# A change to a kernel

A Trainium2 kernel in raw Bass. Each change is traced through the code before it is run; then its result is given, and at the end why.

## The inputs

From the reference program:

~~~python
kernel_name = 'mk_prb_d1_jaxref_r8_b80a78'
~~~

The reference program's inputs, by name, type and shape:

~~~text
L0_attn_x: float32 [2, 2048, 128]
L0_attn_W_spin: float32 [128, 128]
L0_attn_b_spin: float32 [128]
L0_attn_W_global: float32 [128, 128]
L0_attn_W_J: float32 [128, 128]
L0_attn_beta: float32 [1]
L0_ffn_Wg: float32 [16, 128]
L0_ffn_bg: float32 [16]
L0_ffn_Wgu: float32 [16, 128, 256]
L0_ffn_bgu: float32 [16, 256]
L0_ffn_Wd: float32 [16, 128, 128]
L0_ffn_bd: float32 [16, 128]
~~~

## The kernel

This version passes the check below. Parts that the changes do not touch are left out, as marked.

~~~python
from contextlib import ExitStack
import concourse.bass as bass
from concourse import mybir
F32 = mybir.dt.float32
F32R = mybir.dt.float32r
BF16 = mybir.dt.bfloat16
U32 = mybir.dt.uint32
I32 = mybir.dt.int32
ALU = mybir.AluOpType
ACT = mybir.ActivationFunctionType
AX = mybir.AxisListType
P = 128
# ... lines 13 to 15 left out
def build(nc, x, W_spin, b_spin, W_global, W_J, beta, Wg, bg, Wgu, bgu, Wd, bd, out):
    NB, N, D = x.shape
    NE, _, F2 = Wgu.shape
    F = F2 // 2
    assert D == P and F == P and N % 512 == 0
    TB = N // P
    NT = NB * TB
    CB = TB // 4
    NCH = NT // 4
    NP = TB // 2
    NSLOT_TILES = 2 * NT + NE
    NG = NSLOT_TILES // 4
    WC = F2 + D
# ... lines 29 to 33 left out
    slots_x = nc.dram_tensor("slots_x", [NSLOT_TILES * P, D], F32, kind="Internal").ap()
    slots_y = nc.dram_tensor("slots_y", [NSLOT_TILES * P, D], F32, kind="Internal").ap()
    part = nc.dram_tensor("part", [P, TB, D], F32, kind="Internal").ap()
    bias_parts = nc.dram_tensor("bias_parts", [2, NE, WC], F32, kind="Internal").ap()
    slots_x_v = slots_x.rearrange("(s p) d -> p s d", p=P)
    slots_y_v = slots_y.rearrange("(s p) d -> p s d", p=P)
    with ExitStack() as ctx:
        def sb(name, shape, dt=F32):
            return ctx.enter_context(nc.sbuf_tensor(name, shape, dt))
        def ps(name, shape):
            return ctx.enter_context(nc.psum_tensor(name, shape, F32))
        def sem(name):
            return ctx.enter_context(nc.semaphore(name))
        xn = sb("xn", [P, NT, D])
        sTh, sTl = sb("sTh", [P, N], F32R), sb("sTl", [P, N], F32R)
        sh, sl = sb("sh", [P, TB, D], F32R), sb("sl", [P, TB, D], F32R)
        prob = sb("prob", [P, 2, N])
# ... lines 51 to 58 stand in the diff
        th = sb("th", [P, 512])
        xy = sb("xy", [P, 4, 4, D])
        sg = sb("sg", [P, 2, D])
        xb = sb("xb", [P, 2, D])
        rb = sb("rb", [P, 2, D])
        ident = sb("ident", [P, P])
# ... lines 65 to 68 left out
        wspTh, wspTl = sb("wspTh", [P, P], F32R), sb("wspTl", [P, P], F32R)
# ... lines 70 to 80 left out
        mx4 = sb("mx4", [P, 2, 4])
        nmax = sb("nmax", [P, 2])
        dn = sb("dn", [P, NT, 4])
        den = sb("den", [P, 2])
        rden = sb("rden", [P, 2])
# ... lines 86 to 93 stand in the diff
        rev, j128 = sgf[:, 6 * NE:7 * NE], sgf[:, 7 * NE:7 * NE + NT]
        stats = sgf[:, 7 * NE + NT:7 * NE + NT + 6 * TB].rearrange("p (t s) -> p t s", s=6)
        wgu_st = prob[:].rearrange("p a n -> p (a n)").rearrange("p (e f) -> p e f", e=NE)
        wd_st = xy[:].rearrange("p a b d -> p (a b d)").rearrange("p (e f) -> p e f", e=NE)
        w4_st = gu_sb[:, 0].rearrange("p a n -> p (a n)")[:, 0:4 * P].rearrange("p (a n) -> p a n", a=4)
        b_st = gu_sb[0:NE, 1].rearrange("p a n -> p (a n)")[:, 0:WC]
        b_ad = th[0:NE, 0:WC]
        S = ps("S", [P, 4, 512])
        T = ps("T", [P, 2, 512])
        O = ps("O", [P, 512])
        M = ps("M", [P, 512])
# ... lines 105 to 109 left out
        rstd_in, rstd_mid = sem("rstd_in"), sem("rstd_mid")
        xn_ready = sem("xn_ready")
        wt_turned, wt_hi, wt_done = sem("wt_turned"), sem("wt_hi"), sem("wt_done")
        t_fill, t_hi, t_lo = sem("t_fill"), sem("t_hi"), sem("t_lo")
        m_fill, m_hi, m_lo = sem("m_fill"), sem("m_hi"), sem("m_lo")
        xT_used = sem("xT_used")
# ... lines 116 to 121 stand in the diff
        wb_clear, b_out, b_in = sem("wb_clear"), sem("b_out"), sem("b_in")
        score_done = sem("score_done")
        max4 = sem("max4")
        max_ready = sem("max_ready")
        exp_done = sem("exp_done")
        pv_done, oT_ready, back_done = sem("pv_done"), sem("oT_ready"), sem("back_done")
# ... lines 128 to 134 left out
        xg_in = [sem("xg_in0"), sem("xg_in1")]
        y_out = [sem("y_out0"), sem("y_out1")]
        gu_done, gate_ready, up_ready, au_ready = sem("gu_done"), sem("gate_ready"), sem("up_ready"), sem("au_ready")
        th_ready, ga_ready, y_done, y_ready = sem("th_ready"), sem("ga_ready"), sem("y_done"), sem("y_ready")
        T_PRO = [0, 0]
        n = NCH + CB
        T_ATT = [n, 0]
        n += 4 * TB
        T_MOE = n
        n += 2 * NG
        T_PRO[1] = n
        n += 2 * CB
        T_ATT[1] = n
        M_PRO = [0, CB + NP]
        M_ATT = [CB, CB + NP + CB]
# ... lines 150 to 155 left out
        def _(sp):
            with nc.allow_non_contiguous_dma(reason="small vectors"):
                for b in range(NB):
                    sp.dma_start(xn[:, b * TB:(b + 1) * TB], x_v[b]).then_inc(ld_x[b], 16)
                    if b == 0:
# ... lines 161 to 168 left out
                        sp.dma_start(b_st[:, F2:WC], bd).then_inc(ld_b, 16)
                sp.dma_start(wd_st, Wd.rearrange("e k n -> k e n")).then_inc(ld_d, 16)
                sp.dma_start(wgu_st, Wgu.rearrange("e k n -> k e n")).then_inc(ld_gu, 16)
                sp.wait_ge(consts, 2)
                sp.dma_start(
# ... lines 174 to 182 stand in the diff
                sp.wait_ge(zeroed, 16)
                for k in range(NP):
# ... lines 185 to 187 left out
                    sp.wait_ge(fin_ready, k + 1)
                    sp.dma_start(part[:, 2 * k:2 * k + 2], xb[:]).then_inc(xb_out, 16)
# ... lines 190 to 199 stand in the diff
                    if k:
                        sp.wait_ge(rb_out, k * 16)
# ... lines 202 to 209 left out
        def _(pool):
# ... lines 211 to 232 left out
            def sg_step(g):
# ... lines 234 to 236 left out
                if k == 0:
                    pool.wait_ge(t_lo, T_PRO[g // NP] + (NCH + CB if g == 0 else 2 * CB))
                    pool.wait_ge(g_ready, g // NP + 1)
                nc.gpsimd.tensor_tensor(sg[:], sh[:, 2 * k:2 * k + 2].bitcast(F32), sl[:, 2 * k:2 * k + 2].bitcast(F32),
# ... lines 241 to 246 stand in the diff
                for t in range(per * k, per * k + per):
                    for c in range(2):
                        pool.indirect_dma_start(slots_x, bass.IndirectOffsetOnAxis(ap=posu[:, c, t:t + 1], axis=0),
                                                xn[:, t], None).then_inc(scat, 16)
# ... lines 251 to 258 stand in the diff
                sg_step(NP + k)
                for side, (g_sem, t0) in enumerate(((gat_a, 2 * k), (gat_b, TB + 2 * k))):
# ... lines 261 to 269 left out
        def _(pe):
            def three(o, ah, al, bh, bl, start=True, stop=True):
                nc.tensor.matmul(o, ah, bh, start=start, stop=False)
                nc.tensor.matmul(o, ah, bl, start=False, stop=False)
                return nc.tensor.matmul(o, al, bh, start=False, stop=stop)
            def t_free(n):
                if not isinstance(n, int) or n >= 2:
                    pe.wait_ge(t_lo, n - 1)
            def turn(n, tile, parity, ready=None):
                t_free(n)
                for a in range(4):
                    m = nc.tensor.transpose(T[:, parity, a * P:(a + 1) * P], tile(a), ident[:])
                m.then_inc(t_fill, 1)
            pe.wait_ge(consts, 9)
            pe.wait_ge(ld_w, 112)
            for a in range(3):
# ... lines 286 to 306 stand in the diff
                    t_free(n)
                    pe.wait_ge(m_lo, M_PRO[b] + c + 1)
                    for a in range(4):
                        o = T[:, n % 2, a * P:(a + 1) * P]
# ... lines 311 to 313 left out
            def global_row(b):
                pe.wait_ge(mean_ready, b + 1)
                nc.tensor.matmul(O[:, 0:D], mean_bc, wglT[:], start=True, stop=True).then_inc(g_done, 1)
            mean_bc = oT[:, 0:P]
            s_rows(0, NCH)
            global_row(0)
            pe.wait_ge(oh_ready, 1)
# ... lines 321 to 350 stand in the diff
                pe.wait_ge(oT_ready, g + 1)
                nc.tensor.transpose(O[:, 2 * P:3 * P], oT[:, 0:P], ident[:])
                nc.tensor.transpose(O[:, 3 * P:4 * P], oT[:, P:2 * P], ident[:]).then_inc(back_done, 1)
            def attention(b):
                q0, g0, n0, m0 = b * TB, b * NP, T_ATT[b], M_ATT[b]
                energy(b, 0, m0)
                pe.wait_ge(m_lo, m0 + 1)
                pe.wait_ge(g_ready, b + 1)
                if b == 0:
# ... lines 360 to 450 stand in the diff
        @block.scalar
        def _(act):
            def hi(n, parity, dst, src=None):
                act.wait_ge(t_fill, n + 1)
                nc.scalar.activation(dst, T[:, parity].rearrange("p (a b) -> p a b", a=4), ACT.Copy).then_inc(t_hi, 1)
# ... lines 456 to 460 left out
            nc.scalar.activation(wspTh[:], S[:, 0, 0:P], ACT.Copy).then_inc(wt_hi, 1)
            nc.scalar.activation(wjTh[:], S[:, 0, P:2 * P], ACT.Copy).then_inc(wt_hi, 1)
            nc.scalar.activation(wglT[:], S[:, 0, 2 * P:3 * P], ACT.Copy).then_inc(wt_hi, 1)
            nc.scalar.activation(wgTh[:], S[:, 0, 3 * P:3 * P + NE], ACT.Copy).then_inc(wt_hi, 1)
            def spin_hi(b, c):
# ... lines 466 to 486 stand in the diff
                if c == 5:
                    act.wait_ge(ld_gu, 16)
                    for s in range(2):
                        nc.scalar.activation(wh[:, :, s * F:(s + 1) * F],
                                             wgu_st.rearrange("p e (f s) -> p s e f", s=2)[:, s], ACT.Copy).then_inc(w_hi, 1)
            for c in range(CB):
                hi(NCH + c, c % 2, sh[:, 4 * c:4 * c + 4])
            act.wait_ge(g_done, 1)
            nc.scalar.activation(gb[:], O[:, 0:D], ACT.Copy).then_inc(g_ready, 1)
            act.wait_ge(dlt, 1)
            nc.scalar.activation(mk[:, 5], mk[:, 4], ACT.Exp).then_inc(exp_dlt, 1)
            def energy_hi(m, scores_seen):
# ... lines 499 to 514 stand in the diff
            def tanh_step(g):
                act.wait_ge(pre_ready, g + 1)
                nc.scalar.activation(sg[:], sg[:], ACT.Tanh, scale=betac[:]).then_inc(tanh_ready, 1)
            def attention(b):
                q0, g0, n0, m0 = b * TB, b * NP, T_ATT[b], M_ATT[b]
                if b == 0:
# ... lines 521 to 550 stand in the diff
                    act.wait_ge(ga_ready, g)
                nc.scalar.activation(th[:], gu_sb[:, u, 0], ACT.Tanh, scale=ALPHA / 2).then_inc(th_ready, 1)
            def y_copy(g, u, stored):
                act.wait_ge(y_done, g + 1)
                if not (isinstance(stored, int) and stored == 0):
                    act.wait_ge(y_out[u], stored)
                nc.scalar.activation(xy[:, 2 + u], (O, M)[u][:].rearrange("p (a d) -> p a d", a=4),
                                     ACT.Copy).then_inc(y_ready, 1)
            act.wait_ge(routed, 1)
# ... lines 560 to 589 stand in the diff
                hi(T_PRO[1] + CB + c, c % 2, sh[:, 4 * c:4 * c + 4])
            act.wait_ge(g_done, 2)
            nc.scalar.activation(gb[:], O[:, 0:D], ACT.Copy).then_inc(g_ready, 1)
            attention(1)
        @block.vector
        def _(dve):
            v = nc.vector
            count = [0]
            def link(ins):
                count[0] += 1
                ins.then_inc(dchain, 1)
                dve.wait_ge(dchain, count[0])
            def lo(n, parity, dst, high):
                dve.wait_ge(t_hi, n + 1)
                v.tensor_tensor(dst, T[:, parity].rearrange("p (a b) -> p a b", a=4), high.bitcast(F32),
                                ALU.subtract).then_inc(t_lo, 1)
# ... lines 606 to 615 left out
            def normalise(b):
                dve.wait_ge(ld_x[b], 16)
                for t in range(TB):
                    ins = v.bn_stats(stats[:, t], xn[:, b * TB + t])
                link(ins)
                for t in range(TB):
                    ins = v.bn_aggr(mv[:, t], stats[:, t])
                ins.then_inc(rstd_in, 1)
                dve.wait_ge(rstd_mid, b + 1)
                link(v.reciprocal(rstd[:], rstd[:]))
                for t in range(TB):
                    ins = v.tensor_scalar(xn[:, b * TB + t], xn[:, b * TB + t], mv[:, t, 0:1], rstd[:, t:t + 1],
                                          ALU.subtract, ALU.mult)
                    if t % 4 == 3:
                        ins.then_inc(xn_ready, 1)
# ... lines 631 to 633 left out
            v.tensor_tensor(wjTl[:], S[:, 0, P:2 * P], wjTh[:].bitcast(F32), ALU.subtract)
            v.tensor_tensor(wgTl[:], S[:, 0, 3 * P:3 * P + NE], wgTh[:].bitcast(F32), ALU.subtract).then_inc(wt_done, 1)
            dve.wait_ge(ld_b, 32)
            bt = b_st[:, 0:F2].rearrange("p (f s) -> p s f", s=2)
# ... lines 638 to 661 stand in the diff
            dve.wait_ge(w_hi, 3)
            for s in range(2):
                v.tensor_tensor(wl[:, :, s * F:(s + 1) * F], wgu_st.rearrange("p e (f s) -> p s e f", s=2)[:, s],
                                wh[:, :, s * F:(s + 1) * F].bitcast(F32), ALU.subtract).then_inc(w_lo, 1)
            sh3 = [P, NT, NE]
# ... lines 667 to 681 stand in the diff
                link(v.tensor_tensor(KEY, src, bc(mk[:, 2 * c], sh3, 2), ALU.is_equal))
                link(v.tensor_tensor(KEY, KEY, bc(rev, sh3, 1), ALU.mult))
                link(v.tensor_reduce(mk[:, 2 * c + 1], KEY, AX.X, ALU.max))
                link(v.tensor_tensor(oh, KEY, bc(mk[:, 2 * c + 1], sh3, 2), ALU.is_equal))
# ... lines 686 to 699 left out
            flat = [P, NE, NT]
# ... lines 701 to 703 left out
            link(v.tensor_tensor_scan(INC, MASKE, TOT, 0.0, ALU.mult, ALU.add))
            link(v.tensor_copy(small[:, 0], INCE[:, :, NT - 1]))
            KE = KEY.rearrange("p t e -> p (t e)").rearrange("p (e t) -> p e t", e=NE)
# ... lines 707 to 714 stand in the diff
            link(v.tensor_tensor(A, S[:, 0].rearrange("p (t e) -> p t e", t=NT), INCE.rearrange("p e t -> p t e"), ALU.add))
# ... lines 716 to 742 stand in the diff
                dve.wait_ge(den_ready, 2 * g + 1)
                v.reciprocal(rden[:], den[:]).then_inc(den_ready, 1)
# ... lines 745 to 747 left out
                for a in range(2):
                    ins = v.scalar_tensor_tensor(out=sg[:, a], in0=O[:, (2 + a) * P:(3 + a) * P], scalar=rden[:, a:a + 1],
                                                 in1=sg[:, a], op0=ALU.mult, op1=ALU.add)
                ins.then_inc(pre_ready, 1)
            def add_experts(dst, side, t, k, half_base, done):
                for c in range(2):
                    for a in range(2):
                        ins = v.scalar_tensor_tensor(out=dst[:, a], in0=xy[:, side, 2 * a + c],
# ... lines 756 to 761 left out
            def base(b, i):
# ... lines 763 to 768 left out
                dve.wait_ge(gat_b, 64 * (i + 1))
                add_experts(xb, 1, 2 * i + TB, i, 1, base_ready)
# ... lines 771 to 789 stand in the diff
            def gate_up(g, u):
                dve.wait_ge(gu_done, g + 1)
                t3 = S[:, 2 * u:2 * u + 2].rearrange("p b (a s f) -> p (b a) s f", a=2, s=2)
# ... lines 793 to 825 stand in the diff
            mean_step(1)
            for c in range(CB):
                lo(T_PRO[1] + CB + c, c % 2, sl[:, 4 * c:4 * c + 4], sh[:, 4 * c:4 * c + 4])
# ... lines 829 to 847 left out
~~~

## The check

Each version is built for the chip and then run in the instruction-level simulator with its race detector on. The run must end, and the outputs must be finite and agree with the reference within bounds. A version can fail by a data race, a semaphore race, a deadlock, NaN or inf, wrong values, a read of memory that it has not written, or a refusal by the build. The simulator fills memory that was never written with NaN and refuses most reads of bytes that still belong to an earlier tile.

## Change 1, to the kernel above

~~~diff
--- before.py
+++ after.py
@@ -51,8 +51,6 @@
         pTh, pTl = sb("pTh", [P, TB, 2 * P], F32R), sb("pTl", [P, TB, 2 * P], F32R)
         wh, wl = sb("wh", [P, NE, WC], F32R), sb("wl", [P, NE, WC], F32R)
         wb = sb("wb", [P, NE, WC], F32R)
-        xTh, xTl = sb("xTh", [P, 4, P], F32R), sb("xTl", [P, 4, P], F32R)
-        gTh, gTl = sb("gTh", [P, 4, P], F32R), sb("gTl", [P, 4, P], F32R)
         eTh, eTl = sb("eTh", [P, 2 * P], F32R), sb("eTl", [P, 2 * P], F32R)
         oT = sb("oT", [P, 2 * P])
         gu_sb = sb("gu_sb", [P, 2, 2, 512])
@@ -86,8 +84,16 @@
         iot = sb("iot", [P, NSLOT_TILES], I32)
         w12 = sb("w12", [P, 2, NT])
         posu = sb("posu", [P, 2, NT], U32)
-        eidf, iotf = oT[0:1, 0:NSLOT_TILES], oT[0:1, NSLOT_TILES:2 * NSLOT_TILES]
+        lst = sb("lst", [1, 3, NSLOT_TILES])
+        eidf, etmp, iotf = (lst[:, k] for k in range(3))
+        ends = sb("ends", [P, NE])
         eid = sb("eid", [1, NSLOT_TILES], I32)
+        pTh_flat, pTl_flat = (w[:].rearrange("p a b -> p (a b)") for w in (pTh, pTl))
+        def part_slot(k):
+            return tuple(w[:, 512 * k:512 * k + 512].rearrange("p (a b) -> p a b", a=4) for w in (pTh_flat, pTl_flat))
+        xT = [part_slot(0), part_slot(1)]
+        gT = [part_slot(2), part_slot(3)]
+        b_hl = tuple(w[0:NE, 2048:2048 + WC] for w in (pTh_flat, pTl_flat))
         mk = rb[:].rearrange("p a b -> p (a b)").rearrange("p (k t) -> p k t", t=NT)
         sgf = sg[:].rearrange("p a b -> p (a b)")
         small = sgf[:, 0:6 * NE].rearrange("p (k e) -> p k e", e=NE)
@@ -116,6 +122,7 @@
         log_done = sem("log_done")
         mean_ready, g_done, g_ready = sem("mean_ready"), sem("g_done"), sem("g_ready")
         dlt, exp_dlt = sem("dlt"), sem("exp_dlt")
+        echain, eid_ready = sem("echain"), sem("eid_ready")
         oh_ready, rank_done, routed = sem("oh_ready"), sem("rank_done"), sem("routed")
         w_hi, w_lo = sem("w_hi"), sem("w_lo")
         b_adj, b_hi, b_lo = sem("b_adj"), sem("b_hi"), sem("b_lo")
@@ -174,9 +181,9 @@
                     slots_x.rearrange("(p r) d -> p (r d)", p=P).rearrange("p (a n) -> p a n", n=2 * D),
                     bc(xb[:].rearrange("p a d -> p (a d)"), [P, NSLOT_TILES // 2, 2 * D], 1)).then_inc(zeroed, 16)
                 sp.wait_ge(b_hi, 1)
-                sp.dma_start(bias_parts[0], pTh[0:NE].rearrange("p a b -> p (a b)")[:, 0:WC].bitcast(F32)).then_inc(b_out, 16)
+                sp.dma_start(bias_parts[0], b_hl[0].bitcast(F32)).then_inc(b_out, 16)
                 sp.wait_ge(b_lo, 1)
-                sp.dma_start(bias_parts[1], pTl[0:NE].rearrange("p a b -> p (a b)")[:, 0:WC].bitcast(F32)).then_inc(b_out, 16)
+                sp.dma_start(bias_parts[1], b_hl[1].bitcast(F32)).then_inc(b_out, 16)
                 sp.wait_ge(b_out, 32)
                 sp.wait_ge(wb_clear, 1)
                 sp.dma_start(wb[0:2].bitcast(F32), bias_parts).then_inc(b_in, 16)
@@ -190,10 +197,13 @@
                 sp.wait_ge(scat, 16 * 2 * NT)
                 for u in range(2):
                     sp.dma_start(xy[:, u], slots_x_v[:, 4 * u:4 * u + 4]).then_inc(xg_in[u], 16)
-                for j in range(NG // 2 - 1):
-                    for u in range(2):
-                        sp.wait_ge(gu_done, 2 * j + u + 1)
-                        sp.dma_start(xy[:, u], slots_x_v[:, 8 * j + 8 + 4 * u:8 * j + 12 + 4 * u]).then_inc(xg_in[u], 16)
+                for g in range(NG + 2):
+                    if 2 <= g + 2 < NG:
+                        sp.wait_ge(gu_done, g + 1)
+                        sp.dma_start(xy[:, g % 2], slots_x_v[:, 4 * g + 8:4 * g + 12]).then_inc(xg_in[g % 2], 16)
+                    if g >= 2:
+                        sp.wait_ge(y_ready, g - 1)
+                        sp.dma_start(slots_y_v[:, 4 * g - 8:4 * g - 4], xy[:, 2 + g % 2]).then_inc(y_out[g % 2], 16)
                 for k in range(NP):
                     sp.wait_ge(xb_out, k * 16 + NP * 16)
                     sp.dma_start(xb[:], x_v[1][:, 2 * k:2 * k + 2]).then_inc(xb_in, 16)
@@ -241,6 +251,15 @@
                                         ALU.add).then_inc(sg_half, 1)
                 pool.wait_ge(sg_half, g + 1)
                 nc.gpsimd.tensor_tensor(sg[:], sg[:], bc(gb[:], [P, 2, D], 1), ALU.add).then_inc(sg_ready, 1)
+            nc.gpsimd.tensor_copy(iotf, iot[0:1, :]).then_inc(echain, 1)
+            for e in range(NE - 1):
+                pool.wait_ge(echain, max(1, 2 * e))
+                nc.gpsimd.tensor_scalar(etmp if e else eidf, iotf, ends[0:1, e:e + 1], None, ALU.is_ge).then_inc(echain, 1)
+                if e:
+                    pool.wait_ge(echain, 2 * e + 1)
+                    nc.gpsimd.tensor_tensor(eidf, eidf, etmp, ALU.add).then_inc(echain, 1)
+            pool.wait_ge(echain, 2 * NE - 2)
+            nc.gpsimd.tensor_copy(eid[:], eidf).then_inc(eid_ready, 1)
             per = NT // NP
             for k in range(NP):
                 sg_step(k)
@@ -251,8 +270,9 @@
                 fin(k)
             with pool.Fori(0, NG // 2) as j:
                 for u in range(2):
-                    pool.wait_ge(y_ready, 2 * j + u + 1)
-                    pool.dma_start(slots_y_v[:, bass.ds(8 * j + 4 * u, 4)], xy[:, 2 + u]).then_inc(y_out[u], 16)
+                    pool.wait_ge(up_ready, 2 * j + u + 1)
+                    pool.wait_ge(gate_ready, 2 * j + u + 1)
+                    nc.gpsimd.tensor_tensor(gu_sb[:, u, 1], gu_sb[:, u, 1], gu_sb[:, u, 0], ALU.mult).then_inc(au_ready, 1)
             pool.wait_ge(y_out[0], 16 * (NG // 2))
             pool.wait_ge(y_out[1], 16 * (NG // 2))
             for k in range(NP):
@@ -286,21 +306,27 @@
                 nc.tensor.transpose(S[:, 0, a * P:(a + 1) * P], w4_st[:, a], ident[:])
             nc.tensor.transpose(S[:, 0, 3 * P:3 * P + NE], w4_st[0:NE, 3], ident[0:NE, 0:NE]).then_inc(wt_turned, 1)
             pe.wait_ge(wt_done, 1)
-            pairs = ((xTh, xTl), (gTh, gTl))
+            def spin(c, m):
+                xh, xl = xT[c % 2]
+                if m:
+                    pe.wait_ge(m_lo, m)
+                three(M[:], wspTh[:], wspTl[:], flat(xh), flat(xl)).then_inc(m_fill, 1)
+            def flat(ap):
+                return ap.rearrange("p a b -> p (a b)")
+            def turn_tokens(b, c, n):
+                pe.wait_ge(xn_ready, b * CB + c + 1)
+                turn(n, lambda a: xn[:, b * TB + 4 * c + a], n % 2)
+            turn_tokens(0, 0, 0)
             for c in range(NCH):
-                pe.wait_ge(xn_ready, c + 1)
-                turn(c, lambda a: xn[:, 4 * c + a], c % 2)
+                if c + 1 < NCH:
+                    turn_tokens((c + 1) // CB, (c + 1) % CB, c + 1)
                 pe.wait_ge(t_lo, c + 1)
-                xh, xl = pairs[c % 2]
+                xh, xl = xT[c % 2]
                 for a in range(4):
                     m = three(S[:, 3, (4 * c + a) * NE:(4 * c + a + 1) * NE], xh[:, a], xl[:, a], wgTh[:], wgTl[:])
+                m.then_inc(log_done, 1)
                 if c < CB:
-                    if c:
-                        pe.wait_ge(m_lo, c)
-                    three(M[:], wspTh[:], wspTl[:], xh[:].rearrange("p a b -> p (a b)"),
-                          xl[:].rearrange("p a b -> p (a b)")).then_inc(m_fill, 1)
-                else:
-                    m.then_inc(log_done, 1)
+                    spin(c, c)
             def s_rows(b, n0):
                 for c in range(CB):
                     n = n0 + c
@@ -321,30 +347,33 @@
             ohb = th[:].bitcast(BF16)[:, 0:NT * NE]
             nc.tensor.matmul(S[:, 0], tri[:], ohb, start=True, stop=True)
             nc.tensor.matmul(S[:, 1], onesb[:], ohb, start=True, stop=True).then_inc(rank_done, 1)
-            def scores(q, half):
-                for j in range(4):
+            def score(q, half, j):
+                if not (isinstance(q, int) and q == 0):
                     pe.wait_ge(exp_done, 4 * q - 4 + j + 1)
-                    o = S[:, j]
-                    e_h, e_l = eTh[:, half * P:(half + 1) * P], eTl[:, half * P:(half + 1) * P]
-                    three(o, e_h, e_l, sTh[:, 512 * j:512 * j + 512], sTl[:, 512 * j:512 * j + 512]).then_inc(score_done, 1)
+                e_h, e_l = eTh[:, half * P:(half + 1) * P], eTl[:, half * P:(half + 1) * P]
+                three(S[:, j], e_h, e_l, sTh[:, 512 * j:512 * j + 512],
+                      sTl[:, 512 * j:512 * j + 512]).then_inc(score_done, 1)
             def energy(b, i, m):
                 pe.wait_ge(m_lo, m)
                 lo, hi = sTl[:, bass.ds(i * 2 * P, 2 * P)], sTh[:, bass.ds(i * 2 * P, 2 * P)]
                 three(M[:, 0:2 * P], wjTh[:], wjTl[:], hi, lo).then_inc(m_fill, 1)
-            def turn_probs(q, half, n):
+            def turn_prob(q, half, n, j):
+                t_free(n + j)
+                pe.wait_ge(exp_done, 4 * q + j + 1)
+                for a in range(4):
+                    m = nc.tensor.transpose(T[:, j % 2, a * P:(a + 1) * P],
+                                            prob[:, half, (4 * j + a) * P:(4 * j + a + 1) * P], ident[:])
+                m.then_inc(t_fill, 1)
+            def stage(q, half, n):
                 for j in range(4):
-                    t_free(n + j)
-                    pe.wait_ge(exp_done, 4 * q + j + 1)
-                    for a in range(4):
-                        m = nc.tensor.transpose(T[:, j % 2, a * P:(a + 1) * P],
-                                                prob[:, half, (4 * j + a) * P:(4 * j + a + 1) * P], ident[:])
-                    m.then_inc(t_fill, 1)
+                    turn_prob(q, half, n, j)
+                    score(q + 1, 1 - half, j)
             def values(g, n):
                 if isinstance(g, int):
                     pe.wait_ge(pre_ready, g)
                 for t in range(TB):
                     if t % 4 == 0:
-                        pe.wait_ge(t_lo, n + t // 4 + 1)
+                        pe.wait_ge(t_lo, n + 4 + t // 4 + 1)
                     m = three(O[:, 0:2 * P], sh[:, t], sl[:, t], pTh[:, t], pTl[:, t], start=t == 0, stop=t == TB - 1)
                 m.then_inc(pv_done, 1)
             def turn_back(g):
@@ -360,91 +389,92 @@
                     pe.wait_ge(routed, 1)
                 else:
                     pe.wait_ge(up_ready, NG)
-                scores_first(q0)
-                scores(q0 + 1, 1)
+                for j in range(4):
+                    score(q0, 0, j)
+                stage(q0, 0, n0)
                 with pe.Fori(0, NP - 1) as i:
                     energy(b, i + 1, m0 + i + 1)
-                    turn_probs(q0 + 2 * i, 0, n0 + 8 * i)
                     pe.wait_ge(m_lo, m0 + i + 2)
-                    scores(q0 + 2 * i + 2, 0)
-                    turn_probs(q0 + 2 * i + 1, 1, n0 + 8 * i + 4)
-                    values(g0 + i, n0 + 8 * i + 4)
-                    scores(q0 + 2 * i + 3, 1)
+                    stage(q0 + 2 * i + 1, 1, n0 + 8 * i + 4)
+                    values(g0 + i, n0 + 8 * i)
+                    stage(q0 + 2 * i + 2, 0, n0 + 8 * i + 8)
                     turn_back(g0 + i)
                 i = NP - 1
-                turn_probs(q0 + 2 * i, 0, n0 + 8 * i)
-                turn_probs(q0 + 2 * i + 1, 1, n0 + 8 * i + 4)
-                values(g0 + i, n0 + 8 * i + 4)
+                for j in range(4):
+                    turn_prob(q0 + 2 * i + 1, 1, n0 + 8 * i + 4, j)
+                values(g0 + i, n0 + 8 * i)
                 turn_back(g0 + i)
-            def scores_first(q):
-                if q:
-                    scores(q, 0)
-                    return
-                for j in range(4):
-                    three(S[:, j], eTh[:, 0:P], eTl[:, 0:P], sTh[:, 512 * j:512 * j + 512],
-                          sTl[:, 512 * j:512 * j + 512]).then_inc(score_done, 1)
             attention(0)
             def turn_slots(n, u, bank, count):
                 pe.wait_ge(xg_in[u], count)
                 turn(n, lambda a: xy[:, u, a], bank)
-            def gate_up(g, u, n, idx):
+            def gated_fill(g):
+                return T_MOE + 2 * g + 2
+            def rows_fill(g):
+                return T_MOE + 2 * g - 1
+            def experts_of(g):
+                return [pe.value_load(eid[0:1, bass.ds(4 * g + a, 1)], min_val=0, max_val=NE - 1) for a in range(4)]
+            def gate_up(g, u, n):
+                experts = experts_of(g)
                 pe.wait_ge(t_lo, n + 1)
                 if not (isinstance(g, int) and g < 2):
                     pe.wait_ge(up_ready, g - 1)
-                for a in range(4):
-                    e = pe.value_load(eid[0:1, idx(a)], min_val=0, max_val=NE - 1)
+                xh, xl = xT[0]
+                for a, e in enumerate(experts):
                     o = S[:, 2 * u + a // 2, (a % 2) * F2:(a % 2 + 1) * F2]
                     cols = bass.ds(e * WC, F2)
                     nc.tensor.matmul(o, onesr[:], wb2[:, cols], start=True, stop=False)
-                    m = three(o, xTh[:, a], xTl[:, a], wh2[:, cols], wl2[:, cols], start=False)
+                    m = three(o, xh[:, a], xl[:, a], wh2[:, cols], wl2[:, cols], start=False)
                 m.then_inc(gu_done, 1)
-            def down(g, u, n, idx):
+            def turn_gated(g, u, n, bank):
+                pe.wait_ge(ga_ready, g + 1)
+                turn(n, lambda a: gu_sb[:, u, 1, a * P:(a + 1) * P], bank)
+            def down(g, u, n):
+                experts = experts_of(g)
                 pe.wait_ge(t_lo, n + 1)
-                if not (isinstance(g, int) and g == 0):
-                    pe.wait_ge(y_ready, g)
-                bank = (O, M)[u]
-                for a in range(4):
-                    e = pe.value_load(eid[0:1, idx(a)], min_val=0, max_val=NE - 1)
+                if not (isinstance(g, int) and g < 2):
+                    pe.wait_ge(y_ready, g - 1)
+                gh, gl = gT[u]
+                for a, e in enumerate(experts):
                     cols = bass.ds(e * WC + F2, D)
-                    o = bank[:, a * P:(a + 1) * P]
+                    o = (O, M)[u][:, a * P:(a + 1) * P]
                     nc.tensor.matmul(o, onesr[:], wb2[:, cols], start=True, stop=False)
-                    m = three(o, gTh[:, a], gTl[:, a], wh2[:, cols], wl2[:, cols], start=False)
+                    m = three(o, gh[:, a], gl[:, a], wh2[:, cols], wl2[:, cols], start=False)
                 m.then_inc(y_done, 1)
+            def expert_step(g, u, count, rows=True, results=True):
+                gate_up(g, u, rows_fill(g))
+                turn_gated(g - 1, 1 - u, gated_fill(g - 1), 0)
+                if rows:
+                    turn_slots(rows_fill(g + 1), 1 - u, 1, count)
+                if results:
+                    down(g - 2, u, gated_fill(g - 2))
             wh2, wl2, wb2 = (w[:].rearrange("p e n -> p (e n)") for w in (wh, wl, wb))
             pe.wait_ge(w_lo, 3)
             pe.wait_ge(b_in, 16)
+            pe.wait_ge(eid_ready, 1)
             pe.wait_ge(pre_ready, NP)
             turn_slots(T_MOE, 0, 0, 16)
-            gate_up(0, 0, T_MOE, lambda a: slice(a, a + 1))
+            gate_up(0, 0, T_MOE)
             turn_slots(T_MOE + 1, 1, 1, 16)
-            def expert_step(g, j, v, last=False):
-                u = (v + 1) % 2
-                n = T_MOE + 2 * g
-                gate_up(g, u, n - 1, lambda a: bass.ds(4 * g + a, 1))
-                turn_gated(g - 1, 1 - u, n, 0)
-                if not last:
-                    turn_slots(n + 1, 1 - u, 1, 16 * (j + 2))
-                down(g - 1, 1 - u, n, lambda a: bass.ds(4 * g - 4 + a, 1))
-            def turn_gated(g, u, n, bank):
-                pe.wait_ge(ga_ready, g + 1)
-                turn(n, lambda a: gu_sb[:, u, 1, a * P:(a + 1) * P], bank)
-            expert_step(1, 0, 0)
-            expert_step(2, 0, 1)
-            with pe.Fori(1, NG // 2 - 1) as j:
-                expert_step(2 * j + 1, j, 0)
-                expert_step(2 * j + 2, j, 1)
-            expert_step(NG - 1, NG // 2 - 1, 0, last=True)
-            turn_gated(NG - 1, 1, T_MOE + 2 * NG - 1, 1)
-            down(NG - 1, 1, T_MOE + 2 * NG - 1, lambda a: slice(4 * (NG - 1) + a, 4 * (NG - 1) + a + 1))
+            expert_step(1, 1, 32, results=False)
+            expert_step(2, 0, 32)
+            expert_step(3, 1, 48)
+            with pe.Fori(2, NG // 2 - 1) as j:
+                expert_step(2 * j, 0, 16 * (j + 1))
+                expert_step(2 * j + 1, 1, 16 * (j + 2))
+            expert_step(NG - 2, 0, 16 * (NG // 2))
+            expert_step(NG - 1, 1, 0, rows=False)
+            down(NG - 2, 0, gated_fill(NG - 2))
+            turn_gated(NG - 1, 1, gated_fill(NG - 1) - 1, 1)
+            down(NG - 1, 1, gated_fill(NG - 1) - 1)
+            turn_tokens(1, 0, T_PRO[1])
             for c in range(CB):
-                turn(T_PRO[1] + c, lambda a: xn[:, TB + 4 * c + a], c % 2)
+                if c + 1 < CB:
+                    turn_tokens(1, c + 1, T_PRO[1] + c + 1)
                 pe.wait_ge(t_lo, T_PRO[1] + c + 1)
-                xh, xl = pairs[c % 2]
                 if c == 0:
                     pe.wait_ge(y_ready, NG)
-                pe.wait_ge(m_lo, M_PRO[1] + c)
-                three(M[:], wspTh[:], wspTl[:], xh[:].rearrange("p a b -> p (a b)"),
-                      xl[:].rearrange("p a b -> p (a b)")).then_inc(m_fill, 1)
+                spin(c, M_PRO[1] + c)
             s_rows(1, T_PRO[1] + CB)
             global_row(1)
             attention(1)
@@ -466,21 +496,24 @@
                 act.wait_ge(m_fill, M_PRO[b] + c + 1)
                 nc.scalar.activation(sTh[:, 512 * c:512 * c + 512], M[:], ACT.Identity, bias=bspin[:],
                                      accum_out=msum[:, c:c + 1]).then_inc(m_hi, 1)
-            bufs = (xTh, gTh)
+            def tokens_hi(b, c, n):
+                if c >= 2:
+                    if b == 0:
+                        act.wait_ge(log_done, c - 1)
+                    if c < CB + 2:
+                        act.wait_ge(m_fill, M_PRO[b] + c - 1)
+                hi(n, n % 2, xT[c % 2][0])
+            tokens_hi(0, 0, 0)
             for c in range(NCH):
-                if c >= 2:
-                    if c - 2 < CB:
-                        act.wait_ge(m_fill, c - 1)
-                    else:
-                        act.wait_ge(log_done, c - 1 - CB)
-                hi(c, c % 2, bufs[c % 2][:])
-                if c < CB:
-                    spin_hi(0, c)
                 if c == CB - 1:
                     act.wait_ge(rstd_in, 2)
                     nc.scalar.activation(rstd[:], mv[:, :, 1], ACT.Sqrt, bias=epsc[:]).then_inc(rstd_mid, 1)
                     act.wait_ge(b_adj, 1)
-                    nc.scalar.activation(pTh[0:NE].rearrange("p a b -> p (a b)")[:, 0:WC], b_ad, ACT.Copy).then_inc(b_hi, 1)
+                    nc.scalar.activation(b_hl[0], b_ad, ACT.Copy).then_inc(b_hi, 1)
+                if c + 1 < NCH:
+                    tokens_hi(0, c + 1, c + 1)
+                if c < CB:
+                    spin_hi(0, c)
                 if c == 4:
                     act.wait_ge(ld_d, 16)
                     nc.scalar.activation(wh[:, :, F2:WC], wd_st, ACT.Copy, scale=0.5).then_inc(w_hi, 1)
@@ -499,16 +532,19 @@
                 act.wait_ge(m_fill, m + 1)
                 act.wait_ge(score_done, scores_seen)
                 nc.scalar.activation(eTh[:], M[:, 0:2 * P], ACT.Copy, scale=SCALE).then_inc(m_hi, 1)
-            def exps(q, half, used):
+            def expo(q, half, j):
+                nc.scalar.activation(prob[:, half, 512 * j:512 * j + 512], S[:, j], ACT.Exp, bias=nmax[:, half:half + 1],
+                                     accum_out=dn2[:, bass.ds(4 * q + j, 1)]).then_inc(exp_done, 1)
+            def prob_hi(n, half, j):
+                hi(n + j, j % 2, pTh[:, 4 * j:4 * j + 4, half * P:(half + 1) * P])
+            def stage(q, half, n):
                 act.wait_ge(max_ready, q + 1)
-                act.wait_ge(t_fill, used)
-                for j in range(4):
-                    nc.scalar.activation(prob[:, half, 512 * j:512 * j + 512], S[:, j], ACT.Exp, bias=nmax[:, half:half + 1],
-                                         accum_out=dn2[:, bass.ds(4 * q + j, 1)]).then_inc(exp_done, 1)
+                expo(q, half, 0)
+                for j in range(3):
+                    expo(q, half, j + 1)
+                    prob_hi(n, half, j)
+                prob_hi(n, half, 3)
             dn2 = dn[:].rearrange("p t j -> p (t j)")
-            def probs_hi(n, half):
-                for j in range(4):
-                    hi(n + j, j % 2, pTh[:, 4 * j:4 * j + 4, half * P:(half + 1) * P])
             def out_T(g):
                 act.wait_ge(pv_done, g + 1)
                 nc.scalar.activation(oT[:], O[:, 0:2 * P], ACT.Copy).then_inc(oT_ready, 1)
@@ -521,30 +557,30 @@
                     act.wait_ge(w_lo, 3)
                     act.wait_ge(b_out, 32)
                 energy_hi(m0, 4 * q0)
-                exps(q0, 0, n0)
-                exps(q0 + 1, 1, n0)
+                stage(q0, 0, n0)
                 with act.Fori(0, NP - 1) as i:
                     energy_hi(m0 + i + 1, 4 * q0 + 8 * i + 8)
-                    probs_hi(n0 + 8 * i, 0)
-                    exps(q0 + 2 * i + 2, 0, n0 + 8 * i + 4)
-                    probs_hi(n0 + 8 * i + 4, 1)
+                    stage(q0 + 2 * i + 1, 1, n0 + 8 * i + 4)
+                    act.wait_ge(max_ready, q0 + 2 * i + 3)
+                    for j in range(4):
+                        expo(q0 + 2 * i + 2, 0, j)
                     out_T(g0 + i)
-                    exps(q0 + 2 * i + 3, 1, n0 + 8 * i + 8)
+                    for j in range(4):
+                        prob_hi(n0 + 8 * i + 8, 0, j)
                     tanh_step(g0 + i)
                 i = NP - 1
-                probs_hi(n0 + 8 * i, 0)
-                probs_hi(n0 + 8 * i + 4, 1)
+                stage(q0 + 2 * i + 1, 1, n0 + 8 * i + 4)
                 out_T(g0 + i)
                 tanh_step(g0 + i)
             attention(0)
-            def rows_hi(n, u, g):
+            def rows_hi(n, bank, g):
                 if not (isinstance(g, int) and g == 0):
                     act.wait_ge(gu_done, g)
-                hi(n, u, xTh[:])
-            def gated_hi(n, g):
-                if not (isinstance(g, int) and g == 0):
-                    act.wait_ge(y_done, g)
-                hi(n, 0, gTh[:])
+                hi(n, bank, xT[0][0])
+            def gated_hi(n, bank, g, u):
+                if not (isinstance(g, int) and g < 2):
+                    act.wait_ge(y_done, g - 1)
+                hi(n, bank, gT[u][0])
             def sigmoid_half(g, u):
                 act.wait_ge(gate_ready, g + 1)
                 if not (isinstance(g, int) and g == 0):
@@ -560,30 +596,28 @@
             rows_hi(T_MOE, 0, 0)
             sigmoid_half(0, 0)
             rows_hi(T_MOE + 1, 1, 1)
-            def expert_step(g, j, v, last=False):
-                u = (v + 1) % 2
-                n = T_MOE + 2 * g
+            def expert_step(g, u, stored, rows=True, results=True):
+                gated_hi(T_MOE + 2 * g, 0, g - 1, 1 - u)
+                if rows:
+                    rows_hi(T_MOE + 2 * g + 1, 1, g + 1)
                 sigmoid_half(g, u)
-                gated_hi(n, g - 1)
-                if not last:
-                    rows_hi(n + 1, 1, g + 1)
-                y_copy(g - 1, 1 - u, 16 * j)
-            expert_step(1, 0, 0)
-            expert_step(2, 0, 1)
-            with act.Fori(1, NG // 2 - 1) as j:
-                expert_step(2 * j + 1, j, 0)
-                expert_step(2 * j + 2, j, 1)
-            expert_step(NG - 1, NG // 2 - 1, 0, last=True)
-            act.wait_ge(y_done, NG - 1)
-            act.wait_ge(t_fill, T_MOE + 2 * NG)
-            nc.scalar.activation(gTh[:], T[:, 1].rearrange("p (a b) -> p a b", a=4), ACT.Copy).then_inc(t_hi, 1)
+                if results:
+                    y_copy(g - 2, u, stored)
+            expert_step(1, 1, 0, results=False)
+            expert_step(2, 0, 0)
+            expert_step(3, 1, 0)
+            with act.Fori(2, NG // 2 - 1) as j:
+                expert_step(2 * j, 0, 16 * j - 16)
+                expert_step(2 * j + 1, 1, 16 * j - 16)
+            expert_step(NG - 2, 0, 16 * (NG // 2 - 2))
+            expert_step(NG - 1, 1, 16 * (NG // 2 - 2), rows=False)
+            y_copy(NG - 2, 0, 16 * (NG // 2 - 1))
+            gated_hi(T_MOE + 2 * NG - 1, 1, NG - 1, 1)
             y_copy(NG - 1, 1, 16 * (NG // 2 - 1))
+            tokens_hi(1, 0, T_PRO[1])
             for c in range(CB):
-                if c >= 2:
-                    act.wait_ge(m_fill, M_PRO[1] + c - 1)
-                else:
-                    act.wait_ge(y_done, NG)
-                hi(T_PRO[1] + c, c % 2, bufs[c % 2][:])
+                if c + 1 < CB:
+                    tokens_hi(1, c + 1, T_PRO[1] + c + 1)
                 spin_hi(1, c)
             act.wait_ge(sg_ready, NP)
             for c in range(CB):
@@ -638,24 +672,21 @@
             v.tensor_copy(b_ad[:, 0:F], bt[:, 0])
             v.tensor_scalar(b_ad[:, F:F2], bt[:, 1], 1.0, None, ALU.add)
             v.tensor_copy(b_ad[:, F2:WC], b_st[:, F2:WC]).then_inc(b_adj, 1)
-            bufs = ((xTh, xTl), (gTh, gTl))
+            def tokens_lo(c, n):
+                lo(n, n % 2, xT[c % 2][1], xT[c % 2][0])
+            tokens_lo(0, 0)
             for c in range(NCH):
-                if c >= 2:
-                    if c - 2 < CB:
-                        dve.wait_ge(m_fill, c - 1)
-                    else:
-                        dve.wait_ge(log_done, c - 1 - CB)
-                lo(c, c % 2, bufs[c % 2][1][:], bufs[c % 2][0][:])
+                if c == CB - 1:
+                    normalise(1)
+                if c + 1 < NCH:
+                    tokens_lo(c + 1, c + 1)
                 if c < CB:
                     spin_lo(0, c)
-                if c == CB - 1:
-                    normalise(1)
             mean_step(0)
             for c in range(CB):
                 lo(NCH + c, c % 2, sl[:, 4 * c:4 * c + 4], sh[:, 4 * c:4 * c + 4])
             dve.wait_ge(b_hi, 1)
-            flat_h, flat_l = (w[0:NE].rearrange("p a b -> p (a b)")[:, 0:WC] for w in (pTh, pTl))
-            v.tensor_tensor(flat_l, b_ad, flat_h.bitcast(F32), ALU.subtract).then_inc(b_lo, 1)
+            v.tensor_tensor(b_hl[1], b_ad, b_hl[0].bitcast(F32), ALU.subtract).then_inc(b_lo, 1)
             dve.wait_ge(w_hi, 1)
             v.scalar_tensor_tensor(out=wl[:, :, F2:WC], in0=wd_st, scalar=0.5, in1=wh[:, :, F2:WC].bitcast(F32),
                                    op0=ALU.mult, op1=ALU.subtract).then_inc(w_lo, 1)
@@ -667,15 +698,13 @@
             buf = [gu_sb[:, a, c].rearrange("p (t e) -> p t e", t=NT) for a in range(2) for c in range(2)]
             buf += [xy[:, a].rearrange("p b d -> p (b d)").rearrange("p (t e) -> p t e", t=NT) for a in range(4)]
             L, KEY, OH1, OH2, A, B_, C, MASK = buf
-            dve.wait_ge(log_done, NCH - CB)
+            dve.wait_ge(log_done, NCH)
             dve.wait_ge(ld_w, 112)
             dve.wait_ge(w_lo, 3)
             dve.wait_ge(consts, 9)
             link(v.tensor_tensor(L, S[:, 3].rearrange("p (t e) -> p t e", t=NT), bc(bgr[:], sh3, 1), ALU.add))
             link(v.tensor_scalar(rev, iot[:, 0:NE], -1.0, float(NE), ALU.mult, ALU.add))
             link(v.tensor_scalar(j128, iot[:, 0:NT], float(P), None, ALU.mult))
-            dve.wait_ge(g_done, 1)
-            link(v.tensor_copy(iotf[:], iot[0:1, :]))
             src = L
             for c, oh in enumerate((OH1, OH2)):
                 link(v.tensor_reduce(mk[:, 2 * c], src, AX.X, ALU.max))
@@ -707,8 +736,8 @@
             link(v.tensor_tensor(KE, bc(small[:, 0], flat, 2), bc(j128, flat, 1), ALU.is_gt))
             link(v.tensor_reduce(small[:, 1], KE, AX.X, ALU.add))
             link(v.memset(small[:, 2], 1.0))
-            link(v.tensor_tensor_scan(small[:, 3], small[:, 2], small[:, 1], 0.0, ALU.mult, ALU.add))
-            link(v.tensor_tensor(small[:, 4], small[:, 3], small[:, 1], ALU.subtract))
+            link(v.tensor_tensor_scan(ends[:], small[:, 2], small[:, 1], 0.0, ALU.mult, ALU.add))
+            link(v.tensor_tensor(small[:, 4], ends[:], small[:, 1], ALU.subtract))
             link(v.tensor_scalar(small[:, 5], small[:, 4], float(P), None, ALU.mult))
             link(v.tensor_tensor(INCE, INCE, TOTE, ALU.subtract))
             link(v.tensor_tensor(INCE, INCE, bc(small[:, 5], flat, 2), ALU.add))
@@ -716,27 +745,29 @@
             for c, oh in enumerate((OH1, OH2)):
                 link(v.tensor_tensor(KEY, oh, A, ALU.mult))
                 link(v.tensor_reduce(mk[:, 6], KEY, AX.X, ALU.add))
-                link(v.tensor_copy(posu[:, c], mk[:, 6]))
-            link(v.tensor_scalar(eidf[:], iotf[:], small[0:1, 3, 0:1], None, ALU.is_ge))
-            for e in range(1, NE - 1):
-                link(v.scalar_tensor_tensor(out=eidf[:], in0=iotf[:], scalar=small[0:1, 3, e:e + 1], in1=eidf[:],
-                                            op0=ALU.is_ge, op1=ALU.add))
-            v.tensor_copy(eid[:], eidf[:]).then_inc(routed, 1)
+                if c == 0:
+                    link(v.tensor_copy(posu[:, c], mk[:, 6]))
+            v.tensor_copy(posu[:, 1], mk[:, 6]).then_inc(routed, 1)
             def energy_lo(m):
                 dve.wait_ge(m_hi, m + 1)
                 v.scalar_tensor_tensor(out=eTl[:], in0=M[:, 0:2 * P], scalar=SCALE, in1=eTh[:].bitcast(F32),
                                        op0=ALU.mult, op1=ALU.subtract).then_inc(m_lo, 1)
-            def maxima(q, half):
-                for j in range(4):
-                    dve.wait_ge(score_done, 4 * q + j + 1)
-                    ins = v.tensor_reduce(mx4[:, half, j:j + 1], S[:, j], AX.X, ALU.max)
-                ins.then_inc(max4, 1)
+            def bank_max(q, half, j):
+                dve.wait_ge(score_done, 4 * q + j + 1)
+                return v.tensor_reduce(mx4[:, half, j:j + 1], S[:, j], AX.X, ALU.max)
+            def tile_max(q, half):
                 dve.wait_ge(max4, q + 1)
                 v.tensor_reduce(nmax[:, half:half + 1], mx4[:, half], AX.X, ALU.max, negate=True).then_inc(max_ready, 1)
-            def probs_lo(n, half):
-                for j in range(4):
-                    cols = slice(half * P, (half + 1) * P)
-                    lo(n + j, j % 2, pTl[:, 4 * j:4 * j + 4, cols], pTh[:, 4 * j:4 * j + 4, cols])
+            def prob_lo(n, half, j):
+                cols = slice(half * P, (half + 1) * P)
+                lo(n + j, j % 2, pTl[:, 4 * j:4 * j + 4, cols], pTh[:, 4 * j:4 * j + 4, cols])
+            def stage(q, half, n):
+                for j in range(3):
+                    prob_lo(n, half, j)
+                    bank_max(q + 1, 1 - half, j)
+                bank_max(q + 1, 1 - half, 3).then_inc(max4, 1)
+                tile_max(q + 1, 1 - half)
+                prob_lo(n, half, 3)
             def combine(g, q):
                 dve.wait_ge(exp_done, 4 * q + 8)
                 v.tensor_reduce(den[:], dn[:, bass.ds(q, 2)], AX.X, ALU.add).then_inc(den_ready, 1)
@@ -771,19 +802,20 @@
             def attention(b):
                 q0, g0, n0, m0 = b * TB, b * NP, T_ATT[b], M_ATT[b]
                 energy_lo(m0)
-                maxima(q0, 0)
-                maxima(q0 + 1, 1)
+                for j in range(4):
+                    ins = bank_max(q0, 0, j)
+                ins.then_inc(max4, 1)
+                tile_max(q0, 0)
+                stage(q0, 0, n0)
                 with dve.Fori(0, NP - 1) as i:
                     energy_lo(m0 + i + 1)
-                    probs_lo(n0 + 8 * i, 0)
-                    maxima(q0 + 2 * i + 2, 0)
-                    probs_lo(n0 + 8 * i + 4, 1)
+                    stage(q0 + 2 * i + 1, 1, n0 + 8 * i + 4)
                     base(b, i)
-                    maxima(q0 + 2 * i + 3, 1)
+                    stage(q0 + 2 * i + 2, 0, n0 + 8 * i + 8)
                     combine(g0 + i, q0 + 2 * i)
                 i = NP - 1
-                probs_lo(n0 + 8 * i, 0)
-                probs_lo(n0 + 8 * i + 4, 1)
+                for j in range(4):
+                    prob_lo(n0 + 8 * i + 4, 1, j)
                 base(b, i)
                 combine(g0 + i, q0 + 2 * i)
             attention(0)
@@ -793,33 +825,36 @@
                 gate, up = (gu_sb[:, u, s].rearrange("p (a f) -> p a f", a=4) for s in range(2))
                 v.tensor_scalar(gate, t3[:, :, 0], LIMIT, None, ALU.min).then_inc(gate_ready, 1)
                 v.tensor_scalar(up, t3[:, :, 1], 1.0 - LIMIT, 1.0 + LIMIT, ALU.max, ALU.min).then_inc(up_ready, 1)
-                dve.wait_ge(up_ready, g + 1)
-                dve.wait_ge(gate_ready, g + 1)
-                v.tensor_tensor(up, up, gate, ALU.mult).then_inc(au_ready, 1)
             def gated(g, u):
                 dve.wait_ge(th_ready, g + 1)
                 dve.wait_ge(au_ready, g + 1)
                 v.scalar_tensor_tensor(out=gu_sb[:, u, 1], in0=th[:], scalar=1.0, in1=gu_sb[:, u, 1],
                                        op0=ALU.add, op1=ALU.mult).then_inc(ga_ready, 1)
-            lo(T_MOE, 0, xTl[:], xTh[:])
+            def rows_lo(n, bank):
+                lo(n, bank, xT[0][1], xT[0][0])
+            def gated_lo(n, bank, u):
+                lo(n, bank, gT[u][1], gT[u][0])
+            def expert_step(g, u, rows=True):
+                gated_lo(T_MOE + 2 * g, 0, 1 - u)
+                if rows:
+                    rows_lo(T_MOE + 2 * g + 1, 1)
+                gate_up(g, u)
+                gated(g, u)
+            rows_lo(T_MOE, 0)
             gate_up(0, 0)
+            rows_lo(T_MOE + 1, 1)
             gated(0, 0)
-            lo(T_MOE + 1, 1, xTl[:], xTh[:])
-            def expert_step(g, vv, last=False):
-                u = (vv + 1) % 2
-                n = T_MOE + 2 * g
-                gate_up(g, u)
-                lo(n, 0, gTl[:], gTh[:])
-                if not last:
-                    lo(n + 1, 1, xTl[:], xTh[:])
-                gated(g, u)
-            with dve.Fori(0, NG // 2 - 1) as j:
-                expert_step(2 * j + 1, 0)
-                expert_step(2 * j + 2, 1)
-            expert_step(NG - 1, 0, last=True)
-            lo(T_MOE + 2 * NG - 1, 1, gTl[:], gTh[:])
+            expert_step(1, 1)
+            with dve.Fori(1, NG // 2 - 1) as j:
+                expert_step(2 * j, 0)
+                expert_step(2 * j + 1, 1)
+            expert_step(NG - 2, 0)
+            expert_step(NG - 1, 1, rows=False)
+            gated_lo(T_MOE + 2 * NG - 1, 1, 1)
+            tokens_lo(0, T_PRO[1])
             for c in range(CB):
-                lo(T_PRO[1] + c, c % 2, bufs[c % 2][1][:], bufs[c % 2][0][:])
+                if c + 1 < CB:
+                    tokens_lo(c + 1, T_PRO[1] + c + 1)
                 spin_lo(1, c)
             dve.wait_ge(back_done, NP)
             dve.wait_ge(tanh_ready, NP)
~~~

### Trace

**1. The diff in its order.**
- Buffers: `xTh, xTl, gTh, gTl` go. `xT[0], xT[1], gT[0], gT[1]` and `b_hl` become views of `pTh`/`pTl`. `lst`, `ends`, and semaphores `echain`, `eid_ready` are new.
- SP: bias stores read `b_hl`. One loop does the `slots_x` loads and the `slots_y` stores.
- Pool: a chain computes `eid`. The MoE loop multiplies up by gate, where it used to store y.
- PE: token turns run one chunk ahead, attention works in `stage`, and `down` lags by two steps.
- ACT and DVE: matching reorders. `wait_ge(t_fill, used)` and DVE's `g_done` wait are gone, and `routed` moves to the `posu[:, 1]` copy.

**2. Shapes.** `S` holds four banks of 512 for N = 2048, so TB=16, CB=4, NP=8. `wd_st` fills 2048 elements, so NE=16. With NB=2, NT=32, NCH=8, NSLOT_TILES=80, NG=20 and WC=384. `pTh_flat` has 4096 columns: slots take 0..2047 and `b_hl` takes 2048..2431. No overlap. SBUF use shrinks (8 KiB leaves, under 1.5 KiB enters).

**3. Prologue.** PE turns chunk c+1 and then reads `xT[c%2]`. ACT overwrites chunk c-2's slot after `log_done >= c-1` and, for c<6, `m_fill >= c-1`. For c=2 that is log_done 1 and m_fill 1, both from chunk 0. For c=5 it is 4 and 4; for c=7 only log_done 6, as chunk 5 has no spin. DVE's low half follows through `t_hi`.
Does `normalise(1)` close a cycle? PE at c=3 waits xn_ready 5. DVE reaches `normalise(1)` after `spin_lo(0, 2)`, which needs PE's spin(2) and ACT's spin_hi(2), both before their c=3 work. ACT then waits rstd_in 2 before asking for fill 4. No cycle.

**4. Bias.** ACT writes `b_hl[0]`, DVE `b_hl[1]`, SP stores both. Columns 2048 up are next written by `prob_hi` in attention(0), after ACT's `wait_ge(b_out, 32)`; `prob_lo` follows `t_hi`. Closed.

**5. Pool's expert list.** The copy gives echain 1. e=0 waits 1, gives 2. e=1 waits 2, gives 3, waits 3, gives 4. e=14 ends at 30 = 2·NE−2, the last wait. `eidf` is written before the first add reads it, and all operands are SBUF fp32 with a [1,1] pointer scalar. PE waits `eid_ready` before any `value_load`.
Who orders the read of `ends` behind DVE's scan? No printed line of the block waits on `routed`. The old scatters read `posu` through Pool too, and no printed Pool line waits for that either. So that wait lies in omitted lines: 211–232, ahead of the block, or 234–236 inside `sg_step`, behind it. The deciding line is left out. If ahead, `routed` covers `ends`, because DVE's scan into `ends` is linked and waited. The same wait would cover `iot` through DVE's `consts` wait.

**6. Routing on DVE.** `posu[:, 0]` is linked, and the `posu[:, 1]` copy follows a linked reduce and carries `routed`. The dropped `g_done` wait protected `oT` from the `iotf` write. `iotf` is now in `lst`, so it has nothing left to guard.

**7. Attention, fills and probabilities.** At i=0, b=0: stage(0) turns fills n0..n0+3 and scores tile 1, giving score_done 8, which is `energy_hi`'s wait of 8i+8. Stage(1) turns n0+4..7 and scores tile 2 with the new `eT`, after m_lo m0+2. Values for t<4 wait t_lo n0+5, which covers fills n0 and n0+4. At i=6, stage(14) scores tile 15, and the tail turns it.
Does `expo` overwrite `prob` before PE has turned it? `expo(2i+2, 0)` reuses tile 2i's half, and ACT already passed the four `t_fill` waits of that tile in `prob_hi`. That closes the dropped wait.
Is `pTh` half 0 overwritten under `values`? ACT runs `out_T` (pv_done g+1) before those `prob_hi`. Closed.

**8. Attention, banks and order.** `score(q+1, j)` waits exp_done 4q+j+1, so bank j has been read. `nmax` of a half is rewritten only after scores that waited on its last exps. `values(g+1)` in bank `O` waits a `t_lo` from a DVE instruction queued behind `combine(g)`; DVE is strict FIFO per the Trainium skill's ScalarE/VectorE queue rule, and the increment is attached to the engine instruction. Bank collision is avoided.
Cycle check inside a stage: turn 3 needs t_lo n+2. DVE's `prob_lo` 0 and 1 come before that, and bank_max 0 needs only score 0. ACT's `expo(j+1)` needs the maxima of its own tile and, in ACT's order, the fills that the earlier `prob_hi` wait for, whose turns wait for exps issued ahead of those `prob_hi`. It runs through.
`base(b, i)` stands before stage(2i+2). Its gather needs Pool past earlier work that depends on combine(i-1), already done. Its first lines are left out.

**9. MoE fills.** T_MOE=76. Rows 0 and 1 are fills 76, 77; step g turns gated g-1 at 76+2g (bank 0) and rows g+1 at 77+2g (bank 1). `gated_fill(g-1)` = 76+2g and `rows_fill(g)` = 75+2g agree. The last gated tile is 115, bank 1, and tokens restart at 116, bank 0. Load counts: step 1 wants group 2, count 32; step 10 (j=5) wants group 11, 96; step 18 wants group 19, 160. All match.

**10. MoE reuse.** `xT[0]`: `rows_hi` waits gu_done g+1 in step g. `gT[(g-1)%2]`: waits y_done g-2, so down(g-3) is finished. `down(g-2)` waits y_ready g-3, so its `O` or `M` bank has been copied out. First uses are covered by `pre_ready` NP and the last m_lo. `gu_sb[:, u]`: DVE's gate_up(g) follows gated_lo(g-1), whose fill comes after turn_gated(g-2) on PE; MATMULs complete in order by the Trainium skill's TensorE page. Pool's product waits both semaphores, and `gated` waits `au_ready` and `th_ready`.

**11. SP and y.** Store of group g-2 waits y_ready g-1, parity g%2. y_copy of group 2 (step 4, j=2) waits 16; group 17 waits 128; group 19 waits 144. Each equals 16·(g//2). Stores total 160 per side, as Pool waits. Could SP block a load? Loading group g+1 in SP trip g-1 follows y_ready g-3, from ACT step g-2. PE needs it in step g. No cycle.

**12. Second prologue.** `spin(0, 12)` waits m_lo 12 = 4+8. tokens_hi(1, 2) waits m_fill 13, chunk 0's spin. `xT[0]` is refilled after fill 116, which PE issues behind the last gate_up and down. y_ready NG guards `M`.

**13. Weighing.** Every printed count and reuse closes. The riskiest new access is Pool's read of `ends`. It depends on an unseen `routed` wait standing above `sg_step`. Next come the shared `pTh`/`pTl` slots, closed by `pv_done`, `gu_done`, `y_done` and PE order. The forecast is a pass, with a race on `ends` as the main remaining risk.

Verdict before the run: it passes the check (chance of passing: 82 in 100).

### Result

The version passed the check.

## Why change 1 passed

A near version deadlocked:

~~~text
DeadlockException: Deadlock detected!
simulate(): machine quiescent with 34 timeline(s) still parked — deadlock:
  core 0 I-267: parked on SemWait { wait: SyncWait { sync_type: semaphore, id: 132, ant_name: Some("routed"), wait_mode: sem_ge_imm, wait_value: Some(1), wait_reg: None }, receive_overhead_ns: 35 }
  core 0 I-3743: parked on SemWait { wait: SyncWait { sync_type: semaphore, id: 115, ant_name: Some("t_fill"), wait_mode: sem_ge_imm, wait_value: Some(5), wait_reg: None }, receive_overhead_ns: 8 }
[cut]
~~~

From that version to this one:

~~~diff
--- before.py
+++ after.py
@@ -506,8 +506,4 @@
             tokens_hi(0, 0, 0)
             for c in range(NCH):
-                if c + 1 < NCH:
-                    tokens_hi(0, c + 1, c + 1)
-                if c < CB:
-                    spin_hi(0, c)
                 if c == CB - 1:
                     act.wait_ge(rstd_in, 2)
@@ -515,4 +511,8 @@
                     act.wait_ge(b_adj, 1)
                     nc.scalar.activation(b_hl[0], b_ad, ACT.Copy).then_inc(b_hi, 1)
+                if c + 1 < NCH:
+                    tokens_hi(0, c + 1, c + 1)
+                if c < CB:
+                    spin_hi(0, c)
                 if c == 4:
                     act.wait_ge(ld_d, 16)
~~~

The pass holds because ACT serves the second batch's normalisation before it asks for that batch's first turned chunk.

At c = 3, PE runs `turn_tokens(1, 0, 4)`, which waits for `xn_ready` 5. Only DVE's `normalise(1)` gives that. It signals `rstd_in` and then waits for `rstd_mid` 2, which comes from ACT's Sqrt. In this version ACT does `act.wait_ge(rstd_in, 2)` and the Sqrt first, and only then `tokens_hi(0, c + 1, c + 1)`. DVE issued `b_adj` before its chunk loop, so that wait closes too.

The near version ran `tokens_hi(0, 4, 4)` first. Its `hi` waits for `t_fill` 5, exactly the value in the message. That gives a cycle: ACT waits for PE's fill, PE for `xn_ready` 5, DVE for `rstd_mid` 2, and that signal comes only from the Sqrt that ACT has not reached. The printed part of the message does not name the PE or DVE waits, so those two come from the code. The parked wait on `routed` is likely a consequence, since DVE never reaches routing.

The deciding rule comes from the code: each engine's program is blocked at its first unmet wait. The message confirms where ACT's chain stopped.

On a chip. No chip run of this version is shown, and a pass in the simulator leaves that open.

The trace in hindsight. Step 3 decided it: it traced `xn_ready` 5, `rstd_in` 2 and the later request for fill 4, and found no cycle. It left out the `b_adj` wait, which DVE satisfies before its chunk loop.

Step 5 is false in "all operands are SBUF fp32": `iot` and `eid` are I32, read and written by the two `tensor_copy` calls. Its echain counts recount correctly (2·16−2 = 30).

Step 5 also rests on left-out lines for the order of `ends`. The pass shows the simulator found no race there, but not which line orders it. Step 8's account of the gather behind `base` rests on left-out lines as well.

Step 13 ranked `ends` as the riskiest place, although the near version broke at the place step 3 closed.

To carry over. When a producer is moved one chunk ahead across a batch boundary, follow the boundary trip through all engines, and check that each engine serves the next batch's handshake (here `rstd_in`/`rstd_mid`) before it waits for data that depends on it.
